# A change to a kernel

A Trainium2 kernel in raw Bass. Each change is traced through the code before it is run; then its result is given, and at the end why.

## The inputs

From the reference program:

~~~python
kernel_name = 'mk_adaln_d2_jaxref_r8_0af8b9'
~~~

The reference program's inputs, by name, type and shape:

~~~text
L0_attn_x: float32 [4, 1024, 128]
L0_attn_qkv_w: float32 [128, 384]
L0_attn_qkv_b: float32 [384]
L0_attn_out_w: float32 [128, 128]
L0_attn_out_b: float32 [128]
L0_attn_proj: float32 [16, 8, 64]
L0_ffn_Wr: float32 [128, 64]
L0_ffn_br: float32 [64]
L0_ffn_Wup: float32 [64, 128, 32]
L0_ffn_bup: float32 [64, 32]
L0_ffn_Wgate: float32 [64, 128, 32]
L0_ffn_bgate: float32 [64, 32]
L0_ffn_Wdown: float32 [64, 32, 128]
L0_ffn_bdown: float32 [64, 128]
L0_c: float32 [4, 128]
L0_wmod: float32 [128, 768]
L1_attn_W_qkv: float32 [384, 128]
L1_attn_W_out: float32 [128, 128]
L1_attn_b_out: float32 [128]
L1_ffn_w_gate: float32 [352, 128]
L1_ffn_w_up: float32 [352, 128]
L1_ffn_w_down: float32 [128, 352]
L1_c: float32 [4, 128]
L1_wmod: float32 [128, 768]
~~~

## The kernel

This version passes the check below. Parts that the changes do not touch are left out, as marked.

~~~python
from contextlib import ExitStack
import concourse.bass as bass
from concourse import mybir
F32 = mybir.dt.float32
F16 = mybir.dt.float16
BF16 = mybir.dt.bfloat16
U32 = mybir.dt.uint32
ALU = mybir.AluOpType
ACT = mybir.ActivationFunctionType
AX = mybir.AxisListType
ds = bass.ds
P = 128
NB = 4
L = 1024
T = NB * L
ST = 512
# ... lines 17 to 19 left out
E, HH = 64, 32
GS, NG = 64, T // 64
BUDGET = NG * 16
EBLK = E * HH // P
FS = 32768.0
LN_EPS = 1e-5
FIRST = 1
I_FF = 352
NBLK = [128, 128, 96]
QW = 6 * P + I_FF
class Chain:
    def __init__(self, eng, sem, turn=None, per=0, first=0):
        self.eng, self.sem, self.turn, self.per, self.n, self.first = eng, sem, turn, per, 0, first
    def __call__(self, ins):
        self.n += 1
        ins.then_inc(self.sem, 1)
        base = 0 if self.turn is None else self.turn * self.per
        self.eng.wait_ge(self.sem, base + self.first + self.n)
    def end(self):
        assert self.turn is None or self.n == self.per, self.n
def split_mm(nc, out, w_hi, w_lo, x_hi, x_lo, start=True, stop=True):
    nc.tensor.matmul(out, w_hi, x_hi, start=start, stop=False)
    nc.tensor.matmul(out, w_lo, x_hi, start=False, stop=False)
    return nc.tensor.matmul(out, w_hi, x_lo, start=False, stop=stop)
def blocks(ap):
# ... lines 45 to 67 stand in the diff
    x_t = x.rearrange("b (s p) d -> (b s) p d", p=P)
    out_t = out.rearrange("b (s p) d -> (b s) p d", p=P)
    ctx = ExitStack()
    with ctx:
        def sb(name, shape, dt=F32):
            return ctx.enter_context(nc.sbuf_tensor(name, shape, dt))
        def scoped(stage):
# ... lines 75 to 79 left out
            def clear():
                nums = sorted(h.num for h in taken)
                runs = [n for n in nums if n - 1 not in nums]
                for first in runs:
                    last = next(n for n in nums if n >= first and n + 1 not in nums)
                    nc.gpsimd.sem_clear(range(first, last + 1))
                nc.all_engine_barrier()
            def sem(name):
                taken.append(stage.enter_context(nc.semaphore(name)))
                return taken[-1]
            stage.callback(clear)
            return sem, stand
        banks = ctx.enter_context(nc.psum_tensor("bank", [P, 8, ST], F32))
        bank = [banks[:, i, :] for i in range(8)]
        XT = sb("XT", [P, T])
        Hhi, Hlo = sb("Hhi", [P, T], F16), sb("Hlo", [P, T], F16)
        ident = sb("ident", [P, P])
# ... lines 97 to 102 stand in the diff
        Wqkv = [sb(f"Wqkv{j}", [P, 3 * P], F16) for j in "hl"]
        projbd = sb("projbd", [P, NH * MF])
        bqk = sb("bqk", [P, 2])
        identb, above = sb("identb", [P, P], BF16), sb("above", [P, P], BF16)
        bv = sb("bv", [P, P])
        Wo0 = sb("Wo0", [P, P])
        causal = sb("causal", [P, P])
        Wrs = [sb(f"Wrs{j}", [P, E], F16) for j in "hl"]
        brb = sb("brb", [P, E])
        RS = sb("RS", [P, T // 2])
        keys = sb("keys", [P, T // 2])
        F2 = sb("F2", [P, T], F16)
# ... lines 115 to 125 left out
        def layer_norm_steps(tag, tmp, sem, l, j0, h32=None):
            NJ = 4
            def tb(name, dt=F32):
                return [tmp.enter_context(nc.sbuf_tensor(f"{tag}_{name}{j}", [P, ST], dt)) for j in range(NJ)]
            sq, rs, xn = tb("sq"), tb("rs"), tb("xn")
            hf = tb("hf") if h32 is None else None
            cen, var = bank[0:4], bank[4:8]
            s_cen, s_sq, s_var, s_ln, s_rs, s_xn, s_h, s_hi, s_lo = (
                sem(f"{tag}_{n}") for n in ("cen", "sq", "var", "ln", "rs", "xn", "h", "hi", "lo"))
            cols = lambda t, j: ds(t * NJ * ST + j * ST, ST)
            def on_pe(pe, t):
                for j in range(NJ):
                    pe.wait_ge(s_xn, FIRST + t * NJ)
# ... lines 139 to 145 left out
            def on_act(act, t):
# ... lines 147 to 149 left out
                for j in range(NJ):
                    act.wait_ge(s_var, FIRST + t * NJ + j + 1)
                    act.wait_ge(s_xn, FIRST + t * NJ)
# ... lines 153 to 156 left out
                for j in range(NJ):
                    b = t * 2 + j // 2
                    act.wait_ge(s_xn, FIRST + t * NJ + j + 1)
                    dst = Hhi if h32 is None else h32
                    act.nop(nofuse=True)
                    nc.scalar.activation(dst[:, cols(t, j)], xn[j][:], ACT.Identity,
                                         bias=mod[:, l, j0, ds(b, 1)],
                                         scale=mod[:, l, j0 + 1, ds(b, 1)]).then_inc(s_hi, 1)
            def on_dve(dve, t):
                for j in range(NJ):
# ... lines 167 to 169 left out
                    nc.vector.tensor_tensor(xn[j][:], cen[j][:, :], rs[j][:], ALU.mult).then_inc(s_xn, 1)
                    if h32 is None:
                        dve.wait_ge(s_xn, FIRST + t * NJ + j + 1)
                        dve.wait_ge(s_lo, FIRST + t * NJ)
                        nc.vector.tensor_scalar(hf[j][:], xn[j][:], mod[:, l, j0 + 1, ds(b, 1)],
                                                mod[:, l, j0, ds(b, 1)], ALU.mult, ALU.add).then_inc(s_h, 1)
                if h32 is None:
                    for j in range(NJ):
                        dve.wait_ge(s_hi, FIRST + t * NJ + j + 1)
                        dve.wait_ge(s_h, FIRST + t * NJ + j + 1)
                        nc.vector.tensor_tensor(Hlo[:, cols(t, j)], hf[j][:], Hhi[:, cols(t, j)],
                                                ALU.subtract).then_inc(s_lo, 1)
# ... lines 182 to 201 left out
        with ExitStack() as tmp:
            sem, _ = scoped(tmp)
            ln_sem, ln_stand = scoped(tmp)
            def tb(name, shape, dt=F32):
                return tmp.enter_context(nc.sbuf_tensor(name, shape, dt))
# ... lines 207 to 211 left out
            wr_f, bd_f = tb("wr_f", [P, E]), tb("bd_f", [P, P])
            wu_f, wg_f = tb("wu_f", [P, E * HH]), tb("wg_f", [P, E * HH])
            w1_f, wo1_f = tb("w1_f", [P, 3, P]), tb("wo1_f", [P, P])
# ... lines 215 to 220 stand in the diff
            s_mods = sem("prep_mods")
            s_load = sem("prep_load")
            s_wo = sem("prep_wo")
# ... lines 224 to 228 left out
            s_q4, s_tr = sem("prep_q4"), sem("prep_tr")
            s_dve, s_lnd = sem("prep_dve"), sem("prep_lnd")
            s_x = [sem(f"prep_x{i}") for i in range(8)]
# ... lines 232 to 238 stand in the diff
                @block.sync
                def _(sp):
                    def load(which, s, dst, src):
                        sp.dma_start(dst, src).then_inc(s, 16)
# ... lines 243 to 253 left out
                    sp.wait_ge(s_zero, 2)
# ... lines 255 to 272 left out
                    sp.wait_ge(s_wo, n_load[4])
                @block.gpsimd
                def _(pool):
# ... lines 276 to 279 left out
                    step(nc.gpsimd.memset(ident[:], 1.0))
                    step(nc.gpsimd.affine_select(out=ident[:], in_=ident[:], compare_op=ALU.is_equal, fill=0.0,
# ... lines 282 to 287 left out
                                                 base=0, pattern=[[-1, P]], channel_multiplier=1))
                    step(nc.gpsimd.memset(above[:], 0.0))
                    step(nc.gpsimd.affine_select(out=above[:], in_=above[:], compare_op=ALU.is_ge, fill=-3e38,
# ... lines 291 to 296 stand in the diff
                        v = spread[E * part:E * part + E, :, :].rearrange("p k (a c) -> p k a c", c=HH)
                        step(nc.gpsimd.affine_select(out=v, in_=v, compare_op=ALU.is_equal, fill=0.0, base=0,
                                                     pattern=[[-4, EBLK], [-1, 4], [0, HH]], channel_multiplier=1))
                    assert step.n == N_CONST
                    pool.wait_ge(s_ew, n_load[1])
                    step = Chain(pool, s_pool)
                    for (hi, lo), src in ((Wrs, wr_f), (Wu, wu_f), (bd, bd_f)):
                        step(nc.gpsimd.tensor_scalar(src[:], src[:], WS, None, ALU.mult))
                        step(nc.gpsimd.tensor_copy(hi[:], src[:]))
                        step(nc.gpsimd.tensor_tensor(lo[:], src[:], hi[:], ALU.subtract))
                    step(nc.gpsimd.tensor_scalar(bg[:], bg[:], WS, None, ALU.mult))
                @block.scalar
                def _(act):
                    for i in range(8):
                        act.dma_start(xin[:, i], x_t[4 * i:4 * i + 4].rearrange("s p d -> p s d")).then_inc(s_x[i], 16)
                    for i in range(8):
                        act.wait_ge(s_xt[i % 2], i // 2 + 1)
                        nc.scalar.copy(XT[:, i * ST:(i + 1) * ST], bank[i % 2][:, :]).then_inc(s_xtd[i % 2], 1)
# ... lines 315 to 320 left out
                def _(pe):
# ... lines 322 to 335 left out
                    pe.wait_ge(s_dve, 1)
# ... lines 337 to 345 left out
                    nc.tensor.transpose(bank[4][:, 3 * P:4 * P], wo1_f[:], ident[:]).then_inc(s_tr, 1)
# ... lines 347 to 355 left out
                def _(dve):
                    step = Chain(dve, s_dve)
                    dve.wait_ge(s_const, N_CONST)
# ... lines 359 to 379 left out
                    fp4_quant(nc, step, wq_n[:], wq_q[:], QW, work).then_inc(s_q4, 1)
# ... lines 381 to 393 left out
        SORT_LOCAL = []
# ... lines 395 to 403 left out
        def compare_exchange(dst, src, size, flip):
# ... lines 405 to 407 left out
            first, second = a[:, :, 0:m], a[:, :, m:size]
# ... lines 409 to 412 left out
        def sort_local(dve, a, stepped, base, pads, scores_in, first, last):
            own = slice(a * SORTED_RUN, (a + 1) * SORTED_RUN)
            for i in range(first, last):
# ... lines 416 to 419 left out
                src = RS[:, own] if i == 0 else pads[(i + 1) % 2][:]
                dst = keys[:, own] if i == len(SORT_LOCAL) - 1 else pads[i % 2][:]
                compare_exchange(dst, src, *SORT_LOCAL[i]).then_inc(stepped, 1)
        class Router:
            def __init__(self, tag, tmp, sem):
                def tb(name, shape):
                    return tmp.enter_context(nc.sbuf_tensor(f"{tag}_{name}", shape, F32))
# ... lines 427 to 440 left out
            def variance(self, pe, ps, u):
                pe.wait_ge(*self.done(u, "sq"))
                nc.tensor.matmul(ps, mean_w[:], self.sq[:], start=True, stop=True).then_inc(self.s["var"], 1)
# ... lines 444 to 484 left out
                nc.vector.tensor_tensor(self.xn[:], self.xn[:], self.rs[:], ALU.mult).then_inc(self.s["xn"], 1)
# ... lines 486 to 505 left out
            def divide_by_sum(self, dve, u):
                step = Chain(dve, self.s["dve"], u, 4, FIRST + 2)
                ex, rc = self.pr, self.rc
# ... lines 509 to 516 left out
        def causal_attention():
            NCH, NU = T // P, T // ST
            with ExitStack() as tmp:
                sem, stand = scoped(tmp)
                def tb(name, shape):
                    return tmp.enter_context(nc.sbuf_tensor("att_" + name, shape, F32))
# ... lines 523 to 535 left out
                psF, psX, psO, psM = bank[0:4], bank[4:6], bank[6], bank[7]
# ... lines 537 to 545 left out
                SORTS = {}
                for a, counts in enumerate(([6, 6, 6, 6, 6, 5, 5, 5], [8, 8, 8, 7, 7, 7], [12, 11, 11, 11])):
                    first = 0
# ... lines 549 to 552 left out
                MERGES = {26: (0, 5), 27: (5, 5)}
                stand()
                with nc.Block() as block:
# ... lines 556 to 561 left out
                    def _(pe):
# ... lines 563 to 642 left out
                        def by_token(t):
                            pe.wait_ge(s_["Od"], FIRST + t + 1)
                            for g in range(2):
                                m = nc.tensor.transpose(psM[:, g * P:(g + 1) * P], ob[:, g * P:(g + 1) * P], ident[:])
                            m.then_inc(s_["To"], 1)
# ... lines 648 to 720 left out
                    def _(act):
# ... lines 722 to 754 left out
                        def gated(s):
                            act.wait_ge(s_["Y"], FIRST + s + 1)
                            act.wait_ge(s_["xu"], FIRST + s)
                            nc.scalar.activation(yt[:], psM, ACT.Identity, bias=ga_bo[:, 0, s // 2:s // 2 + 1],
                                                 scale=mod[:, 0, 2, s // 2:s // 2 + 1]).then_inc(s_["yd"], 1)
# ... lines 760 to 795 left out
                    def _(dve):
# ... lines 797 to 837 left out
                        def sort(t, part):
                            if t in SORTS:
                                a, first, n = SORTS[t]
# ... lines 841 to 843 left out
                            if t in MERGES:
                                first, n = MERGES[t]
# ... lines 846 to 886 left out
        def route():
            ITEMS = T // ST * EBLK
# ... lines 889 to 891 left out
            BY_DVE = AT_SWAP + 10
            IN_ROUNDS, AHEAD = 12, 9
            NU_, NGT, NM = 9, 6, 4
            W = T // 2
            with ExitStack() as tmp:
                sem, stand = scoped(tmp)
                def tb(name, shape, dt=F32):
                    return tmp.enter_context(nc.sbuf_tensor("so_" + name, shape, dt))
# ... lines 900 to 923 left out
                psU, psG = bank[1:4], bank[4:7]
# ... lines 925 to 927 left out
                s_pc, s_dve, s_top = sem("so_pc"), sem("so_dve"), sem("so_top")
# ... lines 929 to 937 left out
                def gate_taken(eng, m):
                    if m >= BY_DVE:
                        eng.wait_ge(s_g, FIRST + m - BY_DVE + 1)
                    elif m >= 0:
                        eng.wait_ge(s_made, FIRST + m + 1)
                stand(dma=s_store)
                with nc.allow_low_precision("counts up to 2048, exact in float16"), nc.Block() as block:
# ... lines 945 to 973 left out
                    def _(act):
# ... lines 975 to 978 left out
                        for m in range(ITEMS):
# ... lines 980 to 983 left out
                            nc.scalar.activation(u[m % NU_][:], psU[m % 3][:, :], ACT.Silu, bias=bu[:, k:k + 1],
                                                 scale=1.0 / WS).then_inc(s_u, 1)
                            if n >= 0:
                                act.wait_ge(s_G, FIRST + m + 1)
                                act.wait_ge(s_u, FIRST + m + 1)
                                if n >= NGT:
# ... lines 990 to 996 stand in the diff
                        for i in range(2):
                            cols = slice(i * W // 2, (i + 1) * W // 2)
# ... lines 999 to 1001 left out
                    def _(sp):
                        def store(first, last):
                            for m in range(first, last):
                                sp.wait_ge(s_made, FIRST + m + 1)
                                sp.dma_start(hidden[:, m // EBLK, m % EBLK, :], made[m % NM][:]).then_inc(s_store[m % NM], 16)
                        store(0, AT_SWAP)
                        sp.wait_ge(s_top, FIRST + 1)
                        sp.dma_start(other[0:E, :], key[1][E:P, :]).then_inc(s_sw, 16)
                        sp.dma_start(other[E:P, :], key[1][0:E, :]).then_inc(s_sw, 16)
                        store(AT_SWAP, ITEMS)
                        for part, src, s in ((0, fhi, s_f), (1, flo, s_fl)):
                            sp.wait_ge(s, FIRST + 2)
                            for half in range(2):
                                dst = F2[E * part:E * part + E, :].rearrange("p (c a t) -> p c a t", a=2, t=P)
                                sp.dma_start(dst[:, :, half, :], src[E * half:E * half + E, :].rearrange(
                                    "p (c t) -> p c t", t=P)).then_inc(s_f2, 16)
                        sp.wait_ge(s_f2, FIRST + 64)
                        for i in range(NM):
                            sp.wait_ge(s_store[i], 16 + 16 * (ITEMS // NM))
                    @block.tensor
                    def _(pe):
                        rt.centre(pe, bank[0], LAST, 0)
                        rt.variance(pe, bank[7], 0)
                        def up_and_gate(first, last):
                            for m in range(first, last):
                                tile, k = m // EBLK, m % EBLK
                                cols, w = slice(tile * ST, tile * ST + ST), slice(k * P, k * P + P)
                                if m > 2:
                                    pe.wait_ge(s_u, FIRST + m - 2)
                                split_mm(nc, psU[m % 3][:, :], Wu[0][:, w], Wu[1][:, w], Hhi[:, cols],
                                         Hlo[:, cols]).then_inc(s_U, 1)
                                gate_taken(pe, m - 3)
                                split_mm(nc, psG[m % 3][:, :], Wg[0][:, w], Wg[1][:, w], Hhi[:, cols],
                                         Hlo[:, cols]).then_inc(s_G, 1)
# ... lines 1036 to 1038 left out
                        at = BY_DVE + AHEAD
# ... lines 1040 to 1042 left out
                        for r in range(ROUNDS):
# ... lines 1044 to 1047 left out
                            up_and_gate(at, at + n)
                            at += n
                        pe.wait_ge(s_eq, FIRST + 1)
                        nc.tensor.matmul(bank[0][:, 0:32], ones16[:], gt[:], start=True, stop=True)
                        nc.tensor.matmul(bank[0][:, 32:64], first_half[:], eq[:], start=True, stop=True)
                        nc.tensor.matmul(bank[0][:, 64:96], below[:], eq[:], start=True, stop=True)
                        nc.tensor.matmul(bank[0][:, 96:128], same_half[:], eq[:], start=True, stop=True).then_inc(s_pe, 1)
# ... lines 1055 to 1067 stand in the diff
                        rt.normalise(dve, LAST, 0)
                        rt.h_low(dve, LAST, 0)
                        rt.less_maximum(dve, bank[7], 0)
# ... lines 1071 to 1091 left out
                        cur, at = key[0], 0
                        def exchange(size, flip, cols=slice(0, W)):
                            nonlocal cur, at
                            at = 1 - at
# ... lines 1096 to 1113 left out
                        cur, at = key[0], 0
# ... lines 1115 to 1123 left out
                        for r in range(ROUNDS):
# ... lines 1125 to 1128 left out
                            nc.vector.tensor_reduce(cnt[:], cmp_[:], AX.X, ALU.add).then_inc(s_cnt, 1)
# ... lines 1130 to 1145 left out
                        nc.vector.tensor_reduce(vv[:, 0:1], gm, AX.X, ALU.min).then_inc(s_vh, 1)
# ... lines 1147 to 1152 left out
                        nc.vector.tensor_reduce(cg16[:], cg[:], AX.X, ALU.max).then_inc(s_cg, 1)
# ... lines 1154 to 1159 left out
                        nc.vector.tensor_reduce(ends[:], run[:, :, P - 1:P], AX.X, ALU.max).then_inc(s_ends, 1)
# ... lines 1161 to 1175 left out
                        for half in range(2):
                            cols = slice(half * W // 2, (half + 1) * W // 2)
                            dve.wait_ge(s_f, FIRST + half + 1)
                            nc.vector.scalar_tensor_tensor(flo[:, cols], other[:, cols], FS, fhi[:, cols], ALU.mult,
                                                           ALU.subtract).then_inc(s_fl, 1)
        def experts():
            NT, AHEAD = T // ST, 2
            with ExitStack() as tmp:
                sem, stand = scoped(tmp)
                def tb(name, n, shape=[P, ST]):
                    return [tmp.enter_context(nc.sbuf_tensor(f"ex_{name}{j}", shape, F32)) for j in range(n)]
                pg, hh = tb("pg", 4, [P, 2, ST]), tb("hh", 4)
                rec, y = tb("rec", 2), tb("y", 1)[0]
                sq, rs, xn, hf = (tb(n, 1)[0] for n in ("sq", "rs", "xn", "hf"))
                psW, psY, psD = bank[0:4], bank[4:6], bank[6]
                psC, psV = bank[7], bank[6]
                s_W, s_hh, s_dn = ([sem(f"ex_{n}{j}") for j in range(4)] for n in ("W", "hh", "dn"))
                s_pg = [sem(f"ex_pg{i}") for i in range(4)]
                s_D, s_dd, s_rec, s_y, s_x = (sem("ex_" + n) for n in ("D", "dd", "rec", "y", "x"))
                s_cen, s_sq, s_var, s_ln, s_rs, s_xn, s_h, s_hi, s_lo = (
                    sem("ex_" + n) for n in ("cen", "sq", "var", "ln", "rs", "xn", "h", "hi", "lo"))
                def upto(eng, s, n):
                    if not isinstance(n, int) or n > 0:
                        eng.wait_ge(s, FIRST + n)
# ... lines 1200 to 1206 left out
                with nc.Block() as block:
                    @block.sync
                    def _(sp):
# ... lines 1210 to 1212 left out
                        def buffer_used(t, i):
                            for k in (2 * i, 2 * i + 1):
                                sp.wait_ge(s_hh[k % 4], FIRST + t * 4 + k // 4 + 1)
# ... lines 1216 to 1332 left out
        def linear_attention():
            EPS = 1e-6
            NT, CH = T // ST, ST // P
            with ExitStack() as tmp:
                sem, stand = scoped(tmp)
                def tb(name, shape):
                    return tmp.enter_context(nc.sbuf_tensor("la_" + name, shape, F32))
# ... lines 1340 to 1344 left out
                at, atT, ot = ([tb(f"{n}{j}", [P, ST]) for j in range(2)] for n in ("at", "atT", "ot"))
# ... lines 1346 to 1348 left out
                s_nd, s_dn, s_rd, s_at, s_t, s_tc, s_o, s_ot, s_x = (
                    sem("la_" + n) for n in ("nd", "dn", "rd", "at", "t", "tc", "o", "ot", "x"))
                def upto(eng, s, n):
                    if n > 0:
                        eng.wait_ge(s, FIRST + n)
                stand()
                psQ, psKV, psA = bank[0:2], bank[2:6], bank[6]
                with nc.Block() as block:
# ... lines 1357 to 1387 left out
                    def _(act):
                        with act.Fori(0, NB) as b:
                            for c in range(NC):
# ... lines 1391 to 1393 left out
                                nc.scalar.copy(vt[i][:, 0:P], psKV[i][:, P:2 * P]).then_inc(s_v[i], 1)
# ... lines 1395 to 1411 left out
                psN, psD, psT, psO = bank[0:2], bank[2:4], bank[4:6], bank[6:8]
                with nc.Block() as block:
# ... lines 1414 to 1446 left out
                    def _(act):
                        for t in range(NT + 1):
                            if t < NT:
                                upto(act, s_t, t + 1)
                                upto(act, s_o, t - 1)
                                nc.scalar.copy(atT[t % 2][:], psT[t % 2][:, :]).then_inc(s_tc, 1)
# ... lines 1453 to 1460 left out
                    def _(dve):
                        for t in range(NT + 2):
                            if t < NT:
# ... lines 1464 to 1468 left out
                                nc.vector.reciprocal(rd[j][:], dn[j][:]).then_inc(s_rd, 1)
# ... lines 1470 to 1475 left out
                            if t > 1:
                                own = slice((t - 2) * ST, (t - 1) * ST)
                                upto(dve, s_ot, t - 1)
                                nc.vector.tensor_tensor(XT[:, own], XT[:, own], ot[t % 2][:], ALU.add).then_inc(s_x, 1)
        def fp4_network():
            CH = ST // P
            NT = T // ST
            with ExitStack() as tmp:
                sem, stand = scoped(tmp)
                def tb(name, shape, dt=F32):
                    return tmp.enter_context(nc.sbuf_tensor("ff_" + name, shape, dt))
                hs, xq, xqT = tb("hs", [P, ST]), tb("xq", [P, ST]), tb("xqT", [P, ST])
                sg = [tb(f"sg{i}", [P, I_FF]) for i in range(2)]
# ... lines 1489 to 1526 stand in the diff
                        def gate_up(t, c):
                            upto(pe, s_e2, t + 1)
                            upto(pe, s_m, t * CH + c - 1)
# ... lines 1530 to 1543 stand in the diff
                            for k, n in enumerate(NBLK):
                                m = nc.tensor.matmul(psY[:, :], wdT[0:n, k, :], hqT[0:n, k, :], start=k == 0, stop=k == 2)
                            m.then_inc(s_Y, 1)
                        def out_by_token(t):
                            upto(pe, s_e4, t)
                            upto(pe, s_xo, t + 1)
                            for c in range(CH):
                                m = nc.tensor.transpose(psX[:, c * P:(c + 1) * P], xo[:, c * P:(c + 1) * P], ident[:])
                            m.then_inc(s_T4, 1)
                        def prologue():
                            by_token(0)
                            by_token(1)
                            quantised_back(0)
                            for c in range(CH):
                                gate_up(0, c)
                            by_token(2)
                            quantised_back(1)
                            gate_up(1, 0)
                            gate_up(1, 1)
                        def turn(t, follow, behind):
# ... lines 1564 to 1588 stand in the diff
                            nc.scalar.copy(xqT[:], psX[:, :]).then_inc(s_e2, 1)
                        def silu(t, c):
# ... lines 1591 to 1601 stand in the diff
                            nc.scalar.copy(ot[:].rearrange("p c d -> p (c d)"), psX[:, :]).then_inc(s_e4, 1)
                        def prologue():
                            take_h(0)
                            take_h(1)
                            take_x(0)
                            for c in range(CH):
                                silu(0, c)
                            take_h(2)
                            take_x(1)
# ... lines 1611 to 1696 stand in the diff
        experts()
        linear_attention()
        H32 = sb("H32", [P, T])
        layer_norm("ln3", 1, 3, H32)
# ... lines 1701 to 1723 left out
~~~

## The check

Each version is built for the chip and then run in the instruction-level simulator with its race detector on. The run must end, and the outputs must be finite and agree with the reference within bounds. A version can fail by a data race, a semaphore race, a deadlock, NaN or inf, wrong values, a read of memory that it has not written, or a refusal by the build. The simulator fills memory that was never written with NaN and refuses most reads of bytes that still belong to an earlier tile.

## Change 1, to the kernel above

~~~diff
--- before.py
+++ after.py
@@ -45,23 +45,33 @@
     return ap.rearrange("p (b k) -> p b k", k=16)
 def by_block(ap):
     return ap.unsqueeze(2).to_broadcast([P, ap.shape[1], 16])
-def fp4_rounding(nc, step, src, n, w):
-    sc, rc, xn, m = w["sc"][:, 0:n // 16], w["rc"][:, 0:n // 16], w["xn"][:, 0:n], w["m"][:, 0:n]
+def fp4_scales(nc, step, src, n, w):
+    sc, rc = w["sc"][:, 0:n // 16], w["rc"][:, 0:n // 16]
     step(nc.vector.tensor_reduce(sc, blocks(src), AX.X, ALU.max, apply_absolute_value=True))
-    step(nc.vector.tensor_scalar(sc, sc, 1.0 / 6.0, 1e-12, ALU.mult, ALU.max))
-    step(nc.vector.reciprocal(rc, sc))
-    step(nc.vector.tensor_scalar(rc, rc, 1.0 - 2.0 ** -24, None, ALU.mult))
-    step(nc.vector.tensor_tensor(blocks(xn), blocks(src), by_block(rc), ALU.mult))
+    step(nc.vector.scalar_tensor_tensor(sc, sc, 1.0 / 6.0, w["tiny"][:, 0:n // 16], ALU.mult, ALU.max))
+    return nc.vector.reciprocal(rc, sc)
+def fp4_divide(nc, src, n, w):
+    return nc.vector.scalar_tensor_tensor(blocks(w["xn"][:, 0:n]), blocks(src), 1.0 - 2.0 ** -24,
+                                          by_block(w["rc"][:, 0:n // 16]), ALU.mult, ALU.mult)
+def fp4_normalise(nc, step, src, n, w):
+    step(fp4_scales(nc, step, src, n, w))
+    return fp4_divide(nc, src, n, w)
+NORMALISE_STEPS = 3
+def fp4_grid(nc, step, n, w):
+    xn, m = w["xn"][:, 0:n], w["m"][:, 0:n]
     step(nc.vector.tensor_scalar(m.bitcast(U32), xn.bitcast(U32), 0x7F800000, None, ALU.bitwise_and))
     step(nc.vector.tensor_scalar(m, m, 1.0, 1.5 * 2.0 ** 22, ALU.max, ALU.mult))
     return nc.vector.tensor_tensor(xn, xn, m, ALU.add)
-ROUNDING_STEPS = 7
-def fp4_quant(nc, step, src, dst, n, w):
+GRID_STEPS = 2
+def fp4_scale(nc, step, dst, n, w):
     xn = w["xn"][:, 0:n]
-    step(fp4_rounding(nc, step, src, n, w))
     step(nc.vector.tensor_tensor(xn, xn, w["m"][:, 0:n], ALU.subtract))
     return nc.vector.tensor_tensor(blocks(dst), blocks(xn), by_block(w["sc"][:, 0:n // 16]), ALU.mult)
-FP4_STEPS = ROUNDING_STEPS + 2
+SCALE_STEPS = 1
+def fp4_quant(nc, step, src, dst, n, w):
+    step(fp4_normalise(nc, step, src, n, w))
+    step(fp4_grid(nc, step, n, w))
+    return fp4_scale(nc, step, dst, n, w)
 def program(nc, x, qkv_w, qkv_b, out_w, out_b, proj, Wr, br, Wup, bup, Wgate, bgate, Wdown, bdown,
             c0, wmod0, W_qkv1, W_out1, b_out1, w_gate, w_up, w_down, c1, wmod1, out):
     hidden = nc.dram_tensor("hidden", (P, T // ST, EBLK, ST), F32, kind="Internal").ap()
@@ -97,6 +107,7 @@
         mean_w = sb("mean_w", [P, P])
         centre_w = sb("centre_w", [P, P])
         eps_ln = sb("eps_ln", [P, 1])
+        tiny = sb("tiny", [P, ST // P * I_FF // 16])
         mod = sb("mod", [P, 2, 6, NB])
         ga_bo = sb("ga_bo", [P, 2, NB])
         gb_tile = sb("gb_tile", [P, NB, L // ST])
@@ -215,6 +226,7 @@
             wq_n, wq_q = tb("wq_n", [P, QW]), tb("wq_q", [P, QW])
             work = {k: tb("prep_" + k, [P, QW]) for k in ("xn", "m")}
             work |= {k: tb("prep_" + k, [P, QW // 16]) for k in ("sc", "rc")}
+            work["tiny"] = tiny
             xin = tb("xin", [P, 8, 4, P])
             s_zero = sem("prep_zero")
             s_const = sem("prep_const")
@@ -232,7 +244,7 @@
             s_xt = [sem(f"prep_xt{i}") for i in range(2)]
             s_xtd = [sem(f"prep_xtd{i}") for i in range(2)]
             n_load = [0, 0, 0, 0, 0]
-            N_CONST = 14
+            N_CONST = 15
             ln_pe, ln_act, ln_dve = layer_norm_steps("ln0", tmp, ln_sem, 0, 0)
             ln_stand()
             with nc.allow_non_contiguous_dma("small transposed weights"), nc.Block() as block:
@@ -291,6 +303,7 @@
                                                  base=0, pattern=[[1, P]], channel_multiplier=-1))
                     step(nc.gpsimd.memset(mean_w[:], 1.0 / P))
                     step(nc.gpsimd.memset(eps_ln[:], LN_EPS))
+                    step(nc.gpsimd.memset(tiny[:], 1e-12))
                     step(nc.gpsimd.memset(ones16[:], 1.0))
                     step(nc.gpsimd.memset(spread[:], 1.0))
                     for part in range(2):
@@ -990,7 +1003,7 @@
                                     act.wait_ge(s_made, FIRST + m - NGT + 1)
                                 nc.scalar.activation(g[n % NGT][:], psG[m % 3][:, :], ACT.Identity,
                                                      bias=bg[:, k:k + 1]).then_inc(s_g, 1)
-                            if n == 24:
+                            if n == 20:
                                 act.wait_ge(s_vh, FIRST + 1)
                                 act.dma_start(vv[0:E, 1:2], vv[E:P, 0:1]).then_inc(s_vo, 16)
                                 act.dma_start(vv[E:P, 1:2], vv[0:E, 0:1]).then_inc(s_vo, 16)
@@ -1055,13 +1068,13 @@
                         up_and_gate(at, at + 1)
                         pe.wait_ge(s_sel, FIRST + 1)
                         nc.tensor.matmul(bank[0][:, 128:160], same_e[:], sel[:], start=True, stop=True).then_inc(s_ne, 1)
-                        up_and_gate(at + 1, at + 4)
+                        up_and_gate(at + 1, at + 7)
                         pe.wait_ge(s_cg, FIRST + 1)
                         nc.tensor.matmul(bank[0][:, 160:161], same_e[:], cg16[:], start=True, stop=True).then_inc(s_cgt, 1)
-                        up_and_gate(at + 4, at + 7)
+                        up_and_gate(at + 7, at + 9)
                         pe.wait_ge(s_ends, FIRST + 1)
                         nc.tensor.matmul(bank[0][:, 176:192], swap[:], ends[:], start=True, stop=True).then_inc(s_ofs, 1)
-                        up_and_gate(at + 7, ITEMS)
+                        up_and_gate(at + 9, ITEMS)
                     @block.vector
                     def _(dve):
                         rt.take_centred(dve, bank[0], 0)
@@ -1489,38 +1502,39 @@
                 hh, hq = tb("hh", [P, CH * I_FF]), tb("hq", [P, CH * I_FF])
                 hqT, xo, ot = tb("hqT", [P, 3, ST]), tb("xo", [P, ST]), tb("ot", [P, CH, P])
                 work_x = {k: tb(k, [P, ST]) for k in ("xn", "m")}
-                work_x |= {k: tb(k, [P, ST // 16]) for k in ("sc", "rc")}
+                work_x["rc"] = tb("rc", [P, ST // 16])
                 work_h = {k: tb(k + "_h", [P, CH * I_FF]) for k in ("xn", "m")}
-                work_h |= {k: tb(k + "_h", [P, CH * I_FF // 16]) for k in ("sc", "rc")}
+                work_h["rc"] = tb("rc_h", [P, CH * I_FF // 16])
+                work_x["tiny"] = work_h["tiny"] = tiny
+                sc_h = [tb(f"sc_h{i}", [P, CH * I_FF // 16]) for i in range(2)]
+                work_h = [work_h | {"sc": sc_h[i]} for i in range(2)]
                 psH, psX, psT, psY = bank[0], bank[1], bank[6], bank[7]
                 psG, psU = (bank[2], bank[4]), (bank[3], bank[5])
+                work_x["sc"] = bank[5][:, I_FF:I_FF + ST // 16]
                 s_hs, s_T1, s_xq, s_T2, s_e2, s_GU, s_sg, s_m, s_T3, s_e3, s_hq, s_Y, s_xo, s_T4, s_e4, s_out, s_dve = (
                     sem("ff_" + n) for n in ("hs", "T1", "xq", "T2", "e2", "GU", "sg", "m", "T3", "e3", "hq", "Y", "xo",
                                              "T4", "e4", "out", "dve"))
-                s_round, s_grid = sem("ff_round"), sem("ff_grid")
+                s_xn, s_hn, s_round, s_grid = (sem("ff_" + n) for n in ("xn", "hn", "round", "grid"))
                 def upto(eng, s, n):
                     if not isinstance(n, int) or n > 0:
                         eng.wait_ge(s, FIRST + n)
-                def turns(eng, prologue, turn):
+                def turns(prologue, turn):
                     prologue()
-                    turn(0, 3, False)
-                    with eng.Fori(0, NT - 4) as r:
-                        turn(r + 1, 3, True)
-                    for t in range(NT - 3, NT):
-                        turn(t, NT - 1 - t, True)
+                    for t in range(NT):
+                        turn(t, NT - 1 - t, t > 0)
                 stand(dma=(s_out,))
                 with nc.Block() as block:
                     @block.tensor
                     def _(pe):
                         def by_token(t):
                             upto(pe, s_hs, t + 1)
-                            upto(pe, s_xq, t)
+                            upto(pe, s_xn, t)
                             for c in range(CH):
                                 m = nc.tensor.transpose(psH[:, c * P:(c + 1) * P], hs[:, c * P:(c + 1) * P], ident[:])
                             m.then_inc(s_T1, 1)
                         def quantised_back(t):
                             upto(pe, s_xq, t + 1)
-                            upto(pe, s_e4, t - 3)
+                            upto(pe, s_e4, t - 2)
                             for c in range(CH):
                                 m = nc.tensor.transpose(psX[:, c * P:(c + 1) * P], xq[:, c * P:(c + 1) * P], ident[:])
                             m.then_inc(s_T2, 1)
@@ -1530,14 +1544,15 @@
                             x_c = xqT[:, c * P:(c + 1) * P]
                             nc.tensor.matmul(psG[c % 2][:, 0:I_FF], x_c, wgT[:], start=True, stop=True)
                             nc.tensor.matmul(psU[c % 2][:, 0:I_FF], x_c, wuT[:], start=True, stop=True).then_inc(s_GU, 1)
-                        def hidden_back(t):
+                        def hidden_back(t, k, ps):
+                            n = NBLK[k]
                             upto(pe, s_hq, t + 1)
-                            for k, n in enumerate(NBLK):
+                            if ps is psT:
                                 upto(pe, s_e3, t * 3 + k)
-                                for c in range(CH):
-                                    at = c * I_FF + k * P
-                                    m = nc.tensor.transpose(psT[0:n, c * P:(c + 1) * P], hq[:, at:at + n], ident[:])
-                                m.then_inc(s_T3, 1)
+                            for c in range(CH):
+                                at = c * I_FF + k * P
+                                m = nc.tensor.transpose(ps[0:n, c * P:(c + 1) * P], hq[:, at:at + n], ident[:])
+                            m.then_inc(s_T3, 1)
                         def down(t):
                             upto(pe, s_e3, t * 3 + 3)
                             upto(pe, s_xo, t)
@@ -1564,25 +1579,27 @@
                             if follow > 0:
                                 gate_up(t + 1, 2)
                                 gate_up(t + 1, 3)
+                            if follow > 2:
+                                by_token(t + 3)
+                            if behind:
+                                out_by_token(t - 1)
+                            hidden_back(t, 0, psT)
                             if follow > 1:
                                 quantised_back(t + 2)
-                            if follow > 2:
-                                by_token(t + 3)
-                            hidden_back(t)
+                            hidden_back(t, 1, psT if follow > 0 else psH)
                             if follow > 1:
                                 gate_up(t + 2, 0)
+                            hidden_back(t, 2, psT if follow > 0 else psU[0])
+                            if follow > 1:
                                 gate_up(t + 2, 1)
                             down(t)
-                            if behind:
-                                out_by_token(t - 1)
-                        turns(pe, prologue, turn)
+                        turns(prologue, turn)
                         out_by_token(NT - 1)
                     @block.scalar
                     def _(act):
                         def take_h(t):
                             upto(act, s_T1, t)
-                            act.nop(nofuse=True)
-                            nc.scalar.copy(hs[:], H32[:, ds(t * ST, ST)]).then_inc(s_hs, 1)
+                            nc.scalar.copy(hs[:], H32[:, t * ST:(t + 1) * ST]).then_inc(s_hs, 1)
                         def take_x(t):
                             upto(act, s_T2, t + 1)
                             upto(act, s_GU, t * CH)
@@ -1591,11 +1608,11 @@
                             upto(act, s_GU, t * CH + c + 1)
                             upto(act, s_m, t * CH + c - 1)
                             nc.scalar.activation(sg[c % 2][:], psG[c % 2][:, 0:I_FF], ACT.Silu).then_inc(s_sg, 1)
-                        def take_hidden(t):
+                        def take_hidden(t, k, ps):
+                            n = NBLK[k]
                             upto(act, s_Y, t)
-                            for k, n in enumerate(NBLK):
-                                upto(act, s_T3, t * 3 + k + 1)
-                                nc.scalar.copy(hqT[0:n, k, :], psT[0:n, :]).then_inc(s_e3, 1)
+                            upto(act, s_T3, t * 3 + k + 1)
+                            nc.scalar.copy(hqT[0:n, k, :], ps[0:n, :]).then_inc(s_e3, 1)
                         def take_out(t):
                             upto(act, s_T4, t + 1)
                             act.wait_ge(s_out, 16 + t * 16)
@@ -1611,86 +1628,100 @@
                             silu(1, 0)
                             silu(1, 1)
                         def turn(t, follow, behind):
+                            if follow > 2:
+                                take_h(t + 3)
                             if follow > 0:
                                 silu(t + 1, 2)
                                 silu(t + 1, 3)
-                            if follow > 2:
-                                take_h(t + 3)
+                            if behind:
+                                take_out(t - 1)
+                            take_hidden(t, 0, psT)
                             if follow > 1:
                                 take_x(t + 2)
-                            take_hidden(t)
+                            take_hidden(t, 1, psT if follow > 0 else psH)
                             if follow > 1:
                                 silu(t + 2, 0)
+                            take_hidden(t, 2, psT if follow > 0 else psU[0])
+                            if follow > 1:
                                 silu(t + 2, 1)
-                            if behind:
-                                take_out(t - 1)
-                        turns(act, prologue, turn)
+                        turns(prologue, turn)
                         take_out(NT - 1)
                     @block.vector
                     def _(dve):
                         step = Chain(dve, s_dve, first=FIRST)
                         gate = gb_tile[:].rearrange("p b j -> p (b j)")
+                        def normalise_x(t):
+                            upto(dve, s_T1, t + 1)
+                            fp4_normalise(nc, step, psH[:, :], ST, work_x).then_inc(s_xn, 1)
                         def quantise_x(t):
-                            upto(dve, s_T1, t + 1)
+                            upto(dve, s_xn, t + 1)
+                            step(fp4_grid(nc, step, ST, work_x))
                             upto(dve, s_T2, t)
-                            fp4_quant(nc, step, psH[:, :], xq[:], ST, work_x).then_inc(s_xq, 1)
+                            fp4_scale(nc, step, xq[:], ST, work_x).then_inc(s_xq, 1)
                             upto(dve, s_xq, t + 1)
                         def gated(t, c):
                             upto(dve, s_sg, t * CH + c + 1)
                             nc.vector.tensor_tensor(hh[:, c * I_FF:(c + 1) * I_FF], sg[c % 2][:],
                                                     psU[c % 2][:, 0:I_FF], ALU.mult).then_inc(s_m, 1)
+                        def hidden_scales(t):
+                            upto(dve, s_m, t * CH + CH)
+                            step(fp4_scales(nc, step, hh[:], CH * I_FF, work_h[t % 2]))
                         def quantise_hidden(t):
-                            upto(dve, s_m, t * CH + CH)
                             upto(dve, s_hq, t)
-                            fp4_rounding(nc, step, hh[:], CH * I_FF, work_h).then_inc(s_round, 1)
+                            fp4_divide(nc, hh[:], CH * I_FF, work_h[t % 2]).then_inc(s_hn, 1)
+                            upto(dve, s_hn, t + 1)
+                            fp4_grid(nc, step, CH * I_FF, work_h[t % 2]).then_inc(s_round, 1)
+                        def scale_hidden(t):
+                            upto(dve, s_round, t + 1)
+                            upto(dve, s_T3, t * 3)
+                            fp4_scale(nc, step, hq[:], CH * I_FF, work_h[t % 2]).then_inc(s_hq, 1)
                         def add_x(t):
                             upto(dve, s_Y, t + 1)
                             upto(dve, s_T4, t)
-                            nc.vector.scalar_tensor_tensor(xo[:], psY[:, :], gate[:, ds(t, 1)], XT[:, ds(t * ST, ST)],
+                            nc.vector.scalar_tensor_tensor(xo[:], psY[:, :], gate[:, t:t + 1], XT[:, t * ST:(t + 1) * ST],
                                                            ALU.mult, ALU.add).then_inc(s_xo, 1)
                         def prologue():
-                            quantise_x(0)
-                            quantise_x(1)
+                            for t in range(2):
+                                normalise_x(t)
+                                quantise_x(t)
                             for c in range(CH):
                                 gated(0, c)
-                        def turn(t, ahead1, ahead2, behind):
+                            hidden_scales(0)
+                        def turn(t, follow, behind):
                             quantise_hidden(t)
-                            if ahead1:
+                            if follow == 0:
+                                scale_hidden(t)
+                            if follow > 0:
                                 gated(t + 1, 0)
                                 gated(t + 1, 1)
-                            if ahead2:
-                                quantise_x(t + 2)
+                            if follow > 1:
+                                normalise_x(t + 2)
+                            if follow > 0:
+                                gated(t + 1, 2)
                             if behind:
                                 add_x(t - 1)
-                            if ahead1:
-                                gated(t + 1, 2)
+                            if follow > 0:
                                 gated(t + 1, 3)
-                        prologue()
-                        turn(0, True, True, False)
-                        before = step.n
-                        with dve.Fori(0, NT - 3) as r:
-                            step = Chain(dve, s_dve, r, ROUNDING_STEPS + FP4_STEPS, FIRST + before)
-                            turn(r + 1, True, True, True)
-                            step.end()
-                        step = Chain(dve, s_dve, first=FIRST + before + (NT - 3) * (ROUNDING_STEPS + FP4_STEPS))
-                        turn(NT - 2, True, False, True)
-                        turn(NT - 1, False, False, True)
+                                hidden_scales(t + 1)
+                            if follow > 1:
+                                quantise_x(t + 2)
+                        turns(prologue, turn)
                         add_x(NT - 1)
                     @block.gpsimd
                     def _(pool):
-                        with pool.Fori(0, NT) as t:
-                            xn, n = work_h["xn"], CH * I_FF
+                        for t in range(NT - 1):
+                            w, n = work_h[t % 2], CH * I_FF
                             pool.wait_ge(s_round, FIRST + t + 1)
-                            nc.gpsimd.tensor_tensor(xn[:], xn[:], work_h["m"][:], ALU.subtract).then_inc(s_grid, 1)
+                            nc.gpsimd.tensor_tensor(w["xn"][:], w["xn"][:], w["m"][:], ALU.subtract).then_inc(s_grid, 1)
                             pool.wait_ge(s_grid, FIRST + t + 1)
-                            pool.wait_ge(s_T3, FIRST + t * 3)
-                            nc.gpsimd.tensor_tensor(blocks(hq[:]), blocks(xn[:]), by_block(work_h["sc"][:]),
+                            upto(pool, s_T3, t * 3)
+                            nc.gpsimd.tensor_tensor(blocks(hq[:]), blocks(w["xn"][:]), by_block(w["sc"][:]),
                                                     ALU.mult).then_inc(s_hq, 1)
                     @block.sync
                     def _(sp):
-                        with sp.Fori(0, NT) as t:
+                        for t in range(NT):
                             sp.wait_ge(s_e4, FIRST + t + 1)
-                            sp.dma_start(out_t[ds(t * CH, CH)].rearrange("c p d -> p c d"), ot[:]).then_inc(s_out, 16)
+                            sp.dma_start(out_t[t * CH:(t + 1) * CH].rearrange("c p d -> p c d"), ot[:]).then_inc(s_out, 16)
                         sp.wait_ge(s_out, 16 + NT * 16)
         causal_attention()
         route()
~~~

### Trace

**Step 1, the diff in order.**
- FP4 helpers: split into scales, divide, grid and scale. The `1e-12` floor becomes an operand `tiny`, and the `1.0 - 2.0 ** -24` factor moves into the divide.
- `tiny`: new SBUF tensor, [P, 88] fp32, filled by one more pool memset. `N_CONST` goes 14 to 15.
- Route: the `s_vh` wait on ACT moves from n == 24 to n == 20. PE batches become at+1..at+7, at+7..at+9 and at+9..ITEMS.
- `fp4_network` buffers: `sc_h` doubled, and `work_x["sc"]` placed in `bank[5][:, 352:384]`. New semaphores `s_xn` and `s_hn`.
- Loops are unrolled. PE, ACT and DVE turns are reordered. The last turn uses psH and psU[0] for hidden transposes, and DVE instead of pool scales the last tile.

**Step 2, helpers and `tiny`.** `ST // P * I_FF // 16` = 4*352/16 = 88 columns. Users take 1120/16 = 70, 512/16 = 32 and 1408/16 = 88, so all fit. The memset is one added step, matching 15, and DVE waits `dve.wait_ge(s_const, N_CONST)` before preparation. Nested `step(fp4_normalise(...))` runs its inner steps first and then waits for the divide. Each dependent pair has a wait.

**Step 3, numerics.** `(src * (1-2^-24)) * rc` replaces `src * (rc * (1-2^-24))`. Both nudge the magnitude down by about one unit in the last place. No coarse change results.

**Step 4, route.** ACT blocks at n = 20 until `s_vh`. The start of `at` is partly left out. With `BY_DVE + AHEAD` and 12 items in the rounds it would be n = 21. Items up to n = 23 then need only `s_u` from n ≤ 20, and n = 24 waits for ACT. The `sel` matmul is issued before the enlarged batch. The DVE lines between `s_vh` and `s_cg` are left out, so nothing more is claimed. The printed lines give no cycle.

**Step 5, hidden buffers.** Can `hidden_scales(t+1)` overwrite a scale that pool still reads? It writes `sc_h[(t+1)%2]`, last read by pool for t-1. `quantise_hidden(t)` has waited `upto(dve, s_hq, t)`, so that read is over. `rc_h` and `hh` are read by the divide of t, and `upto(dve, s_hn, t + 1)` precedes any overwrite. `xn_h` and `m_h` are protected by the same `s_hq` wait. At t = 7 pool has stopped (range 7) and DVE alone gives the eighth `s_hq` increment, after having waited for 7. That closes the mixed-incrementer question.

**Step 6, waits between engines, t = 1.** PE `gate_up(2,2)` needs `s_m` 9, from `gated(2,0)` in the same DVE turn. `by_token(4)` needs hs 5 (`take_h(4)` waits T1 4, already made) and xn 4 (`normalise_x(3)`). `out_by_token(0)` needs xo 1 from `add_x(0)`, which needs Y 1 from turn 0. `quantised_back(3)` needs xq 4, at the end of the DVE turn, and e4 1 from `take_out(0)`. `hidden_back(1,1)` needs e3 4, from `take_hidden(1,0)` ahead of `take_x(3)`. `gate_up(3,1)` needs `s_m` 12, from `gated(2,3)`. No cycle appears.

**Step 7, last turn.** `hidden_back(7,1,psH)` and `hidden_back(7,2,psU[0])` follow `upto(pe, s_hq, 8)`. DVE reaches that after its psH reads and after `gated(7,2)`, which reads bank 3. ACT reads the same `ps` names. The changed banks are safe here.

**Step 8, the scale in PSUM: operands.** `tensor_reduce` reads bank 0 and writes bank 5 as fp32. The next operation takes `sc` from PSUM and `tiny` from SBUF, and `fp4_scale` takes `xn` from SBUF and `sc` from PSUM. That is at most one PSUM tensor input each, so they are legal. `psU[1]` is also bank 5, columns 0:352. `start=True` clears bits and not data, so the columns 352:384 survive.

**Step 9, the scale in PSUM: ordering.** Is every DVE access of bank 5 ordered against `gate_up(t, 1)` and `gate_up(t, 3)`? Prologue: DVE finishes `quantise_x(0)` (xq 1) and starts `normalise_x(1)`, which waits only T1 2. It writes `sc`, reads it twice, and later `fp4_scale` reads it after T2 1. PE runs `by_token(1)`, then `quantised_back(0)` after xq 1, then `gate_up(0,0)` and `gate_up(0,1)`. The waits of `gate_up(0,1)` are `upto(pe, s_e2, 1)` and `upto(pe, s_m, 0)`, and the second is void. `s_e2` = 1 comes from ACT copying psX for tile 0. Neither covers `normalise_x(1)` or `quantise_x(1)`. In the reverse direction DVE waits T1 2 and T2 1, both signalled before `gate_up(0,1)`. So PE's write to `psU[1]` and DVE's reads and writes of `bank[5][:, 352:384]` have no order.

**Step 10, a middle trip.** In turn 1, PE `gate_up(2,3)` waits `s_m` 10, given by `gated(2,1)`. The very next DVE work is `normalise_x(3)`, which waits T1 4, signalled in the previous turn. Its reduction writes bank 5 while PE streams 352 columns into bank 5. The `s_m` increment of `gated(2,1)` releases PE just as DVE goes on to `normalise_x(3)`, so overlap is likely here as well as permitted.

**Step 11, do disjoint columns rescue it?** The Trainium skill, in "PSUM — Partial Sum Buffer", says that a collision goes by bank and 32-partition quadrant. It was measured for a TensorE write against VectorE reads at disjoint columns too, and the chip does not arbitrate. Both accesses span all 128 partitions. Guarding by byte range is not enough.

**Step 12, weighing.** No deadlock, illegal operand or unwritten read follows from the printed lines. The PSUM placement of `work_x["sc"]` leaves an unordered TensorE/VectorE pair on bank 5 from the first `gate_up(0,1)`, and again in every steady turn. The forecast is a data race in the form of a PSUM bank conflict. The remaining doubt is whether the detector compares by bank or only by bytes; by bytes alone, the columns are disjoint and the version would pass.

Verdict before the run: it fails with a data race (chance of passing: 30 in 100).

### Result

The version failed with a data race.

~~~text
PsumBankConflict: PSUM bank conflict (core 0): PE WRITE(bank) and the earlier DVE READ(bank) both use PSUM bank 5, partitions 0-31, and nothing orders them: the earlier instruction is DVE instruction #1279 and engine PE is only synchronized with DVE instructions through #1276.
Prior Instruction I-12039 : DVE Reciprocal wait:S[ff_dve]>=10 out=[dt.float32@ff_rc_set:[[32, 128], [1, 32]]] in=[dt.float32@bank_set+2912:[[4096, 128], [1, 32]]]  update:S[ff_dve]++1
Current Instruction I-11362 :  PE Matmult out=[dt.float32@bank_set+2560:[[4096, 128], [1, 352]]] in=[dt.float32@wuT_set:[[352, 128], [1, 352]], dt.float32@ff_xqT_set+128:[[512, 128], [1, 128]]] start_tensor_calc=True stop_tensor_calc=True tile_size=(128, 128) tile_position=(0, 0)  update:S[ff_GU]++1
~~~

## Trying a fix

Step 9 found this. `bank_set+2912` is `work_x["sc"]`, column 352 of bank 5, and `S[ff_dve]>=10` marks the reciprocal of `normalise_x(1)`; the PE write at +2560 with `ff_xqT_set+128` is `gate_up(0, 1)`. An SBUF scale ends the bank sharing.

~~~diff
--- before.py
+++ after.py
@@ -1511,5 +1511,5 @@
                 psH, psX, psT, psY = bank[0], bank[1], bank[6], bank[7]
                 psG, psU = (bank[2], bank[4]), (bank[3], bank[5])
-                work_x["sc"] = bank[5][:, I_FF:I_FF + ST // 16]
+                work_x["sc"] = tb("sc", [P, ST // 16])
                 s_hs, s_T1, s_xq, s_T2, s_e2, s_GU, s_sg, s_m, s_T3, s_e3, s_hq, s_Y, s_xo, s_T4, s_e4, s_out, s_dve = (
                     sem("ff_" + n) for n in ("hs", "T1", "xq", "T2", "e2", "GU", "sg", "m", "T3", "e3", "hq", "Y", "xo",
~~~

The scale leaves PSUM, so bank 5 keeps only `psU[1]`, whose reuse `s_m` orders. Within DVE, the chain and the `s_xq` wait order each reuse of the new tile. It costs 32 fp32 columns, 128 bytes per partition, the size of the old `sc`; the left-out allocations make a full SBUF the small build risk. The reordered turns may still hide a second race, though the recount of their waits shows none. Chance of passing: 90 in 100.

The patched version passed the check.

The run confirms that the shared bank was the fault and that no second one lay behind it for this check; the 128 bytes per partition fit. The patched version was not run on a chip. The patch cures the fault: no scale access touches PSUM now. It gives up only the PSUM placement of `work_x["sc"]`; the split helpers, `tiny`, the doubled `sc_h` and the reordered turns stay.

## Why change 1 failed

The deciding rule is in the message and on the Trainium skill's page "PSUM — Partial Sum Buffer": accesses of two engines are kept apart by bank and 32-partition quadrant, so disjoint columns do not help. Before the change `sc` was a tile in SBUF, and bank 5 held `psU[1]` alone.

The skill page reports collisions measured at disjoint columns too, with wrong reads or dropped writes. A chip would be harmed whenever the two accesses overlap; how often they do was not run.

The trace in hindsight. The forecast was right. Step 9 decided it and named the unordered pair, `normalise_x(1)` against `gate_up(0,1)`. Step 11 supplied the bank rule.

Step 4 says "Items up to n = 23 then need only `s_u` from n ≤ 20", which is false. `up_and_gate` also calls `gate_taken(pe, m - 3)`, so the item at n = 23 likely needs `s_g` from the one at n = 20 as well; how `n` follows from `m` is left out. ACT issues that increment before its `s_vh` wait, so still no cycle is shown, and the patched version, which keeps these route lines, ran to its end.

The failing run settles step 12's doubt: the detector compares banks, since the columns 352:384 and 0:352 are disjoint and it still objected. The middle-trip overlap of step 10 is likely but not named by the message.

To carry over. When a change parks a small scratch operand in the unused columns of a PSUM bank that matmuls write, check that every access of the scratch is ordered by semaphores against every matmul that writes the same 32-partition quadrants of that bank, whatever the columns.
